# A change to a kernel

A Trainium2 kernel in raw Bass. Each change is traced through the code before it is run; then its result is given, and at the end why.

## The inputs

From the reference program:

~~~python
kernel_name = 'mk_adj_resnorm_d2_adj_r2_60d248'
~~~

The reference program's inputs, by name, type and shape:

~~~text
x: float32 [32, 256, 128]
adj: float32 [32, 256, 256]
L0_gnn_w_se: float32 [3, 128]
L0_gnn_b_se: float32 [3]
L0_gnn_conv1_w: float32 [128, 128, 1]
L0_gnn_bn1_g: float32 [128]
L0_gnn_bn1_b: float32 [128]
L0_gnn_bn1_m: float32 [128]
L0_gnn_bn1_v: float32 [128]
L0_gnn_conv2_w: float32 [128, 128, 17]
L0_gnn_bn2_g: float32 [128]
L0_gnn_bn2_b: float32 [128]
L0_gnn_bn2_m: float32 [128]
L0_gnn_bn2_v: float32 [128]
L0_gnn_w_msg: float32 [128, 128]
L0_gnn_b_msg: float32 [128]
L0_gnn_w_ih: float32 [384, 256]
L0_gnn_b_ih: float32 [384]
L0_gnn_w_hh: float32 [384, 128]
L0_gnn_b_hh: float32 [384]
L1_gnn_eps: float32 [1]
L1_gnn_W1: float32 [128, 256]
L1_gnn_b1: float32 [256]
L1_gnn_W2: float32 [256, 128]
L1_gnn_b2: float32 [128]
~~~

## The kernel

This version passes the check below. Parts that the changes do not touch are left out, as marked.

~~~python
import concourse.bass as bass
from concourse import mybir
from contextlib import ExitStack
import numpy as np
B, N, D = 32, 256, 128
TAPS = 17
HID = 256
NSE = 3
EPS = 1e-5
GB = 4
GROUPS = B // GB
P = 128
PAR = N // P
T = N // PAR
PAIRS = GB // 2
COLS = GB * N
PC = COLS // PAIRS
BLK = PC // P
PAD = (TAPS // 2) // PAR
TL = T + 2 * PAD
NM, NP_, NR = (TAPS + 1) // 2, (TAPS + 1) // 2, TAPS // 2
# ... lines 22 to 30 left out
NFACT = NSE + 2
QW = 32
MSGW = P + 4
MSG_BANKS = ((0, 3), (3, 6), (6, 8))
def laid_out(a):
# ... lines 36 to 40 left out
    vec = np.stack(bn + list(f["L0_gnn_b_ih"].reshape(3, P)) + list(f["L0_gnn_b_hh"].reshape(3, P))
                   + list(f["L1_gnn_b1"].reshape(2, P)) + [np.repeat(f["L1_gnn_eps"], P)], axis=1)
    o["first"] = np.concatenate([vec, f["L0_gnn_conv1_w"][:, :, 0].T], axis=1)
    o["conv2"] = f["L0_gnn_conv2_w"].transpose(1, 2, 0)
# ... lines 45 to 54 stand in the diff
    fp32 = mybir.dt.float32
# ... lines 56 to 59 left out
    adj_v = t["adj"].rearrange("g m b r q n -> g m (b r q n)")
    out_v = out.rearrange("(g h b) (t r) d -> g h t b (r d)", h=PAIRS, b=GB // PAIRS, r=PAR)
    ctx = ExitStack()
    with ctx:
        def sb(name, shape, dt=fp32):
            return ctx.enter_context(nc.sbuf_tensor(name, shape, dt))
        def sem(name):
            return ctx.enter_context(nc.semaphore(name))
        ident_w = sb("ident_w", [P, P])
        ident = ident_w[:, :]
# ... lines 70 to 84 stand in the diff
        bn = sb("bn", [P, 6])
        gbias = sb("gbias", [P, 4])
        minus_half = sb("minus_half", [P, BLK])
# ... lines 88 to 92 left out
        xv = [sb(f"xv{i}", [P, COLS]) for i in range(2)]
        xh = [sb(f"xh{i}", [P, COLS], f32r) for i in range(2)]
        xl = [sb(f"xl{i}", [P, COLS], f32r) for i in range(2)]
        fact = sb("fact", [P, PAR * GB, 2, NFACT])
# ... lines 97 to 108 stand in the diff
        dv = sb("dv", [P, 2, GB, TL])
        sth = sb("sth", [P, 3, GB, TL], f32r)
        stl = sb("stl", [P, 3, GB, TL], f32r)
        usum = sb("usum", [P, GB, PAR, T])
        pre = usum
        xch = sb("xch", [P, GB, PAR, T], f32r)
        xcl = sb("xcl", [P, GB, PAR, T], f32r)
        gbuf = sb("gbuf", [P, 3, PAIRS, PC])
        tr, tz, ghn = (gbuf[:, i, :, :] for i in range(3))
        gwork = sb("gwork", [P, 2, PAIRS, PC])
        nn, xw = gwork[:, 0, :, :], gwork[:, 1, :, :]
# ... lines 120 to 126 stand in the diff
        hid = tail[:, 0:HID // P * COLS].rearrange("p (h f n) -> p h f n", h=PAIRS, f=HID // P)
        ot = tail[:, HID // P * COLS:].rearrange("p (h k d) -> p h k d", h=PAIRS, k=BLK)
# ... lines 129 to 131 left out
        fb = [ctx.enter_context(nc.psum_tensor(f"front{i}", [P, PC], fp32)) for i in range(2)]
        bb = [ctx.enter_context(nc.psum_tensor(f"back{i}", [P, PC], fp32)) for i in range(3)]
        cb = [ctx.enter_context(nc.psum_tensor(f"conv{i}", [P, PC], fp32)) for i in range(3)]
        count = {}
        def stage(name, per_group):
            count[name] = (sem(name), per_group)
            return name
        X_LOADED = stage("x_loaded", 16)
        ADJ_LOADED = stage("adj_loaded", 16)
        STORED = [stage(f"out{h}_stored", 16) for h in range(PAIRS)]
# ... lines 142 to 151 left out
        PRE_READY = stage("pre_ready", 2)
# ... lines 153 to 159 stand in the diff
        FHI_READY = stage("factors_high_ready", 1)
        FLO_READY = stage("factors_low_ready", 1)
# ... lines 162 to 177 stand in the diff
        R_FULL = stage("gate_r_full", 2)
# ... lines 179 to 192 left out
        STATS = [stage(f"stats{k}_ready", 2) for k in (1, 2)]
# ... lines 194 to 202 stand in the diff
        W1_FULL = stage("w1_full", 4)
        HID_READY = stage("hid_ready", 4)
        W2_FULL = stage("w2_full", 2)
        V_READY = stage("v_ready", 2)
        OT_READY = stage("out_ready", 2)
        consts_loaded = sem("consts_loaded")
        first_loaded = sem("first_loaded")
        x_pair0_loaded = sem("x_pair0_loaded")
# ... lines 211 to 216 stand in the diff
        bn_var_ready = sem("bn_var_ready")
        bn_rsqrt_ready = sem("bn_rsqrt_ready")
        bn_ready = sem("bn_ready")
        prep_chain = sem("prep_chain")
        tap_sums = sem("tap_sums")
        w_high = sem("w_high")
        w_low = sem("w_low")
        def wait(eng, name, g, j):
            s, per = count[name]
            v = g * per + j
            if not (isinstance(v, int) and v <= 0):
                eng.wait_ge(s, v)
        def done(ins, name):
            s, per = count[name]
            ins.then_inc(s, 16 if per == 16 else 1)
        def blocks(ap):
            return ap.rearrange("p (k c) -> p k c", c=P)
        def msg_bank(k):
# ... lines 235 to 241 stand in the diff
            return ap.bitcast(fp32)
        def cols(h):
            return slice(h * PC, (h + 1) * PC)
        WHOLE = "whole"
        LAST_ITEMS = ((0, WHOLE), (1, 0), (1, 1))
        def halved(c):
            return c in (0, 1)
        def item(h, c):
            return h + (c if halved(c) else 0)
        def part(c):
            return slice(c * N, (c + 1) * N) if halved(c) else slice(0, PC)
        def part_cols(h, c):
            return slice(h * PC + part(c).start, h * PC + part(c).stop)
        def part_blocks(c):
            return range(c * BLK // 2, (c + 1) * BLK // 2) if halved(c) else range(BLK)
# ... lines 257 to 264 left out
        def bank(kind, h, c, k=0):
            if c is None:
                n = {"gate": 4 * h + k, "y": Y_TILE + h, "agg": AGG_TILE + h, "hid": HID_TILE + 2 * h + k,
                     "out": OUT_TILE + h}[kind]
                return bb[n % 3][:, part(c)]
            return LAST_BANKS[LAST_TILES.index((kind, item(h, c), k)) % 8][:, part(c)]
# ... lines 271 to 279 left out
        block = ctx.enter_context(nc.Block())
        @block.sync
# ... lines 282 to 289 stand in the diff
                dst = out_v[g, h, :, c:c + 1, :] if halved(c) else out_v[g, h, :, :, :]
                done(sp.dma_start(dst, ot[:, h, q, :].rearrange("p (b r) d -> p b (r d)", r=PAR)), STORED[h])
            def prologue():
                sp.dma_start(first_w[:, :], t["first"]).then_inc(first_loaded, 16)
                sp.dma_start(xv[0][:, cols(0)], x_v[0, :, cols(0)]).then_inc(x_pair0_loaded, 16)
# ... lines 295 to 316 stand in the diff
                wait(sp, STORED[0], g, 16)
                wait(sp, STORED[1], g, 32)
            run(sp, prologue, steady, last)
        @block.gpsimd
        def _(pool):
# ... lines 322 to 328 left out
            def rsqrt(k, g, h, c=None):
                q = slice(part_blocks(c).start, part_blocks(c).stop)
                wait(pool, VE[k], g, item(h, c) + 1)
                done(pool.tensor_tensor(rstd[:, k, h, q], rstd[:, k, h, q], minus_half[:, q], ALU.pow), RSTD[k])
            def residual(g, u, h, c=None):
# ... lines 334 to 359 stand in the diff
                pool.memset(three[:, :], 3.0)
                pool.memset(h1[:, :, :, :], 0.0).then_inc(pads_zeroed, 1)
                pool.memset(dv[:, :, :, :], 0.0).then_inc(pads_zeroed, 1)
                pool.memset(full(facthl[:, :, :, :]), 0.0).then_inc(factors_set, 1)
                pool.memset(fact[:, :, :, :], 1.0).then_inc(factors_set, 1)
                pool.wait_ge(exponent_set, 1)
                pool.wait_ge(bn_var_ready, 1)
                pool.tensor_tensor(rs[:, :], rs[:, :], minus_half[:, 0:2], ALU.pow).then_inc(bn_rsqrt_ready, 1)
# ... lines 368 to 398 stand in the diff
                rsqrt(0, g, 0, WHOLE)
# ... lines 400 to 407 stand in the diff
        @block.scalar
        def _(act):
            def high(dst, src, name):
                done(act.activation(dst, src, ACT.Copy), name)
# ... lines 412 to 415 left out
            def h1_out(g, h):
# ... lines 417 to 420 left out
                done(act.activation(h1[:, 2 * h:2 * h + 2, :, PAD:PAD + T].rearrange("p b r t -> p (b r) t"),
                                    blocks(cb[h][:, :]), ACT.Relu, bias=bn[:, 2:3], scale=bn[:, 0:1]), H1_READY)
            def factors_out(g):
                wait(act, FT_FULL, g, 1)
                done(act.activation(factT[:, :, :].rearrange("p s n -> p (s n)"), fb[0][:, :], ACT.Copy), FT_READY)
            def exps(g, b):
# ... lines 427 to 445 stand in the diff
            def gates(g, h, c=None):
                wait(act, HN_FULL, g, item(h, c) + 1)
                done(act.activation(ghn[:, h, part(c)], bank("gate", h, c, 1), ACT.Identity,
                                    bias=gbias[:, 2:3], scale=0.5), GHN_READY)
                wait(act, R_FULL, g, item(h, c) + 1)
                done(act.activation(tr[:, h, part(c)], bank("gate", h, c, 0), ACT.Tanh,
                                    bias=gbias[:, 0:1], scale=0.5), TR_READY)
                wait(act, Z_FULL, g, item(h, c) + 1)
                done(act.activation(tz[:, h, part(c)], bank("gate", h, c, 2), ACT.Tanh,
                                    bias=gbias[:, 1:2], scale=0.5), TZ_READY)
                wait(act, TZ_READY, g, item(h, c) + 1)
                done(act.activation(xw[:, h, part(c)], tz[:, h, part(c)], ACT.Identity, bias=three[:, 0:1]), XW_READY)
                act.activation(tz[:, h, part(c)], tz[:, h, part(c)], ACT.Identity, bias=one[:, 0:1], scale=-1.0)
                wait(act, T2_READY, g, item(h, c) + 1)
# ... lines 460 to 463 left out
            def h_high(g, h, c=None):
                wait(act, AGG_FULL, g, item(h, c) + 1)
                high(hh[:, h, part(c)], bank("agg", h, c), HH_READY)
            def hidden(g, h, c=None):
                for f in range(2):
                    wait(act, W1_FULL, g, 2 * item(h, c) + f + 1)
                    done(act.activation(hid[:, h, f, part(c)], bank("hid", h, c, f), ACT.Relu,
                                        bias=vec[:, B1 + f:B1 + f + 1]), HID_READY)
            def prologue():
# ... lines 473 to 485 left out
                for k in (3, 6):
                    act.wait_ge(tap_sums, k // 3 + 1)
# ... lines 488 to 503 stand in the diff
                xconv_high(0, 0)
                nmp_high(0, 0)
# ... lines 506 to 525 stand in the diff
                h_high(gb, 1)
# ... lines 527 to 537 stand in the diff
                nmp_high(gm, 0)
# ... lines 539 to 557 stand in the diff
                    hidden(g, h, c)
            run(act, prologue, steady, last)
        @block.vector
        def _(dve):
            def low(dst, src, hi, name):
                done(dve.tensor_tensor(dst, src, full(hi), ALU.subtract), name)
# ... lines 564 to 566 left out
            def split(g, st):
                src = (h1[:, :, 1, :], dv[:, 0, :, :], dv[:, 1, :, :])[st]
                if st == 0:
                    wait(dve, H1_READY, g, 2)
                else:
                    wait(dve, DV_READY, g, st)
                wait(dve, CONV_FULL[st], g - 1, 1)
# ... lines 574 to 589 stand in the diff
            def factors(g):
                wait(dve, S_READY, g, 3)
                s = fact[:, :, 0, 1:1 + NSE]
                done(dve.scalar_tensor_tensor(halfsq[:, :, :], s, -0.5, s, ALU.mult, ALU.mult), SSQ_READY)
# ... lines 594 to 600 left out
                done(dve.tensor_copy(sides(0, 0), fact[:, :, :, :]), FHI_READY)
                wait(dve, FHI_READY, g, 1)
# ... lines 603 to 615 stand in the diff
            def shared_sum(g, u, par):
                wait(dve, CONV_FULL[0], g, 1)
                xs = xv[u][:, :].rearrange("p (b r t) -> p b r t", b=GB, r=PAR)
                m = cb[0][:, :].rearrange("p (b t) -> p b t", t=T)
# ... lines 620 to 631 left out
            def gates(g, u, h, c=None):
                wait(dve, GHN_READY, g, item(h, c) + 1)
                wait(dve, TR_READY, g, item(h, c) + 1)
                done(dve.scalar_tensor_tensor(ghn[:, h, part(c)], tr[:, h, part(c)], 1.0, ghn[:, h, part(c)],
                                              ALU.add, ALU.mult), T1_READY)
                wait(dve, IN_FULL, g, item(h, c) + 1)
                wait(dve, T1_READY, g, item(h, c) + 1)
                done(dve.tensor_tensor(ghn[:, h, part(c)], bank("gate", h, c, 3), ghn[:, h, part(c)], ALU.add), T2_READY)
            def gates_end(g, h, c=None):
                wait(dve, N_READY, g, item(h, c) + 1)
                done(dve.tensor_tensor(tr[:, h, part(c)], tz[:, h, part(c)], nn[:, h, part(c)], ALU.mult), F_READY)
                wait(dve, XWX_READY, g, item(h, c) + 1)
                wait(dve, F_READY, g, item(h, c) + 1)
                done(dve.tensor_tensor(tr[:, h, part(c)], tr[:, h, part(c)], xw[:, h, part(c)], ALU.add), Y2_READY)
            def norm_stats(k, g, h, c, src):
                q0, q1 = part_blocks(c).start, part_blocks(c).stop
# ... lines 648 to 651 left out
                wait(dve, STATS[k], g, item(h, c) + 1)
                done(dve.tensor_scalar(rstd[:, k, h, q0:q1], stats[:, k, h, q0:q1, 2], 1.0 / D, (4 * EPS, EPS)[k],
                                       ALU.mult, ALU.add), VE[k])
            def norm_apply(k, g, h, c, src, dst, ready):
                wait(dve, RSTD[k], g, item(h, c) + 1)
# ... lines 657 to 660 left out
            def y_block(h, c):
                tile, q0 = bank("y", h, c), part_blocks(c).start
                return lambda a, b: tile[:, (a - q0) * P:(b - q0) * P]
            def out_block(h):
                return lambda a, b: ot[:, h, a:b, :].rearrange("p q d -> p (q d)")
            def y_stats(g, h, c=None):
                wait(dve, Y_FULL, g, item(h, c) + 1)
# ... lines 668 to 684 stand in the diff
                norm_apply(1, g, h, c, out_block(h), lambda q: ot[:, h, q, :], OT_READY)
            def prologue():
                n = [0]
                def link(ins):
                    n[0] += 1
                    ins.then_inc(prep_chain, 1)
                    dve.wait_ge(prep_chain, n[0])
                def w_low_part(dst, src, hi, k):
                    dve.wait_ge(w_high, k)
                    dve.tensor_tensor(dst, src, full(hi), ALU.subtract).then_inc(w_low, 1)
                dve.wait_ge(first_loaded, 16)
                dve.tensor_scalar(rs[:, 0:1], vec[:, BN1_V:BN1_V + 1], EPS, None, ALU.add)
                dve.tensor_scalar(rs[:, 1:2], vec[:, BN2_V:BN2_V + 1], EPS, None, ALU.add).then_inc(bn_var_ready, 1)
                w_low_part(wl[:, 0, :], c1raw, wh[:, 0, :], 1)
                dve.wait_ge(bn_rsqrt_ready, 1)
                for k in range(2):
# ... lines 701 to 703 left out
                    ins = dve.tensor_tensor(bn[:, c + 2:c + 3], vec[:, 4 * k + 1:4 * k + 2], bn[:, c + 1:c + 2], ALU.subtract)
                ins.then_inc(bn_ready, 1)
# ... lines 706 to 708 left out
                link(dve.tensor_tensor(gbias[:, 0:3], vec[:, BIH:BIH + 3], vec[:, BHH:BHH + 3], ALU.add))
                link(dve.tensor_scalar(gbias[:, 0:2], gbias[:, 0:2], 0.5, None, ALU.mult))
                dve.tensor_scalar(gbias[:, 2:3], vec[:, BHH + 2:BHH + 3], 0.5, None, ALU.mult)
# ... lines 712 to 717 stand in the diff
                    ins = dve.tensor_tensor(msum[:, k:k + n, :], c2raw[:, 2 * k:2 * (k + n):2, :],
                                            c2raw[:, 2 * k + 1:2 * (k + n):2, :], ALU.add)
                    if n < 3:
                        ins = dve.tensor_copy(msum[:, NM - 1, :], c2raw[:, TAPS - 1, :])
                    ins.then_inc(tap_sums, 1)
                w_low_part(wl[:, S_M:S_M + 3, :], msum[:, 0:3, :], wh[:, S_M:S_M + 3, :], 2)
                split(0, 0)
# ... lines 725 to 748 stand in the diff
                w_low_part(w1l[:, :], w1raw, w1h[:, :], 8)
                nmp_low(0, 0)
                nmp_low(0, 1)
                split(1, 0)
                xconv_low(0, 0)
                pre_sum(0, 1)
                split(1, 1)
                xconv_low(0, 1)
# ... lines 757 to 766 stand in the diff
                gates(gb, 1 - u, 1)
                y_stats(gb, 0)
# ... lines 769 to 801 stand in the diff
                    xconv_low(gm, 1)
                    nmp_low(gm, 1)
                    out_apply(gb, 1)
            def last(g, u):
# ... lines 806 to 808 left out
                y_stats(g, 0, WHOLE)
                gates_end(g, 1, 0)
                gates(g, u, 1, 1)
                y_apply(g, 0, WHOLE)
# ... lines 813 to 823 stand in the diff
                out_stats(g, 1, 0)
                out_stats(g, 1, 1)
                for h, c in LAST_ITEMS:
                    out_apply(g, h, c)
            run(dve, prologue, steady, last)
        @block.tensor
        def _(pe):
            def products(bank, terms, first=True, last=True):
                todo = [(a, b) for (ah, al, bh, bl) in terms for (a, b) in ((ah, bh), (ah, bl), (al, bh))]
                for k, (a, b) in enumerate(todo):
                    ins = pe.matmul(bank, a, b, start=first and k == 0, stop=last and k == len(todo) - 1)
                return ins
# ... lines 836 to 838 left out
            def taps(g, st, k0, k1):
                n = (NM, NP_, NR)[st]
                if k0 == 0:
                    wait(pe, ST_READY[st], g, 1)
                    if st == 2:
                        wait(pe, S_READY, g, 3)
                    else:
                        wait(pe, H1_READY, g, st + 1)
                bank = cb[st][:, :].rearrange("p (b t) -> p b t", t=T)
                for k in range(k0, k1):
                    ins = products(bank, [weights("MAB"[st], k) + (sth[:, st, :, k:k + T], stl[:, st, :, k:k + T])],
                                   first=k == 0, last=k == n - 1)
                if k1 == n:
                    done(ins, CONV_FULL[st])
            def conv1(g, u, h):
                wait(pe, U_READY, g - 1, 2) if h == 0 else wait(pe, XSUM_READY, g - 1, 1)
                wait(pe, XL_READY, g, h + 1)
# ... lines 856 to 873 stand in the diff
                        o = (s * PAR + r) * P
                        ins = pe.transpose(fb[0][:, o:o + P], full(a), ident)
                done(ins, FT_FULL)
            def distances(g, b):
# ... lines 878 to 881 left out
                k = slice(b * QW, (b + 1) * QW)
                for rm in range(PAR):
                    ins = pe.matmul(fb[b % 2][:, rm * N:(rm + 1) * N], factT[k, 0, rm * P:(rm + 1) * P],
                                    factT[k, 1, :], start=True, stop=True)
# ... lines 886 to 899 stand in the diff
# ... lines 900 to 902 left out
                r, hn, z, inn = (bank("gate", h, c, k) for k in range(4))
# ... lines 904 to 910 left out
                if i == 0:
                    wait(pe, V_READY, g - 1, 2)
# ... lines 913 to 926 left out
            def y_transpose(g, h, c=None):
# ... lines 928 to 933 left out
# ... lines 934 to 950 stand in the diff
                    if c is None:
                        wait(pe, ((XN_READY, HL_READY), (HL_READY, HID_READY))[h][f], g, 2 - f)
                    else:
                        wait(pe, ((GHN_READY, TZ_READY), (T2_READY, XN_READY), (HL_READY, HL_READY))[i][f], g,
                             ((3, 3), (3, 2), (1, 2))[i][f])
                    wait(pe, HL_READY, g, i + 1)
                    done(products(bank("hid", h, c, f),
                                  [(w1h[:, f * P:(f + 1) * P], w1l[:, f * P:(f + 1) * P],
                                    hh[:, h, part(c)], hl[:, h, part(c)])]), W1_FULL)
            def mlp2(g, h, c=None):
                i = item(h, c)
# ... lines 962 to 971 stand in the diff
# ... lines 972 to 975 left out
                taps(0, M, 0, 3)
# ... lines 977 to 982 stand in the diff
                pe.wait_ge(w_low, 5)
                taps(0, A, 0, 2)
# ... lines 985 to 998 left out
                taps(0, B_, 4, 5)
                conv1(1, 1, 1)
                nmp(0, 1)
                taps(0, B_, 5, NR)
# ... lines 1003 to 1010 stand in the diff
                y_transpose(gb, 0)
                taps(gm, M, 7, NM)
                taps(gm, A, 0, 3)
                y_transpose(gb, 1)
# ... lines 1015 to 1024 stand in the diff
                taps(gm, B_, 1, 2)
                mlp1(gb, 1)
                mlp2(gb, 0)
                taps(gm, B_, 2, 3)
# ... lines 1029 to 1040 left out
            def last(g, u):
                gates(g, u, 0, WHOLE)
                gates(g, u, 1, 0)
                y_transpose(g, 0, WHOLE)
                gates(g, u, 1, 1)
# ... lines 1046 to 1052 stand in the diff
                mlp1(g, 1, 1)
# ... lines 1054 to 1074 left out
~~~

## The check

Each version is built for the chip and then run in the instruction-level simulator with its race detector on. The run must end, and the outputs must be finite and agree with the reference within bounds. A version can fail by a data race, a semaphore race, a deadlock, NaN or inf, wrong values, a read of memory that it has not written, or a refusal by the build. The simulator fills memory that was never written with NaN and refuses most reads of bytes that still belong to an earlier tile.

## Change 1, to the kernel above

~~~diff
--- before.py
+++ after.py
@@ -45,10 +45,11 @@
     ih = f["L0_gnn_w_ih"].reshape(3, P, 2, P).transpose(3, 2, 0, 1)
     hh = f["L0_gnn_w_hh"].reshape(3, P, P).transpose(2, 0, 1)
     o["gates"] = np.concatenate([hh, ih[:, 1], ih[:, 0]], axis=1)
-    o["later"] = np.concatenate([f["L0_gnn_w_msg"].T, f["L0_gnn_w_se"].T, np.zeros((P, 1), np.float32),
-                                 np.tile(f["L0_gnn_b_se"], (P, 1)), np.zeros((P, 1), np.float32), f["L1_gnn_W1"],
-                                 f["L1_gnn_W2"].reshape(2, P, D).transpose(1, 0, 2).reshape(P, 2 * D),
-                                 np.tile(f["L0_gnn_b_msg"], (P, 1)), np.tile(f["L1_gnn_b2"], (P, 1))], axis=1)
+    o["later"] = np.concatenate([f["L0_gnn_w_msg"].T, f["L0_gnn_w_se"].T, np.zeros((P, 1), np.float32), f["L1_gnn_W1"],
+                                 f["L1_gnn_W2"].reshape(2, P, D).transpose(1, 0, 2).reshape(P, 2 * D)], axis=1)
+    brow = np.concatenate([f["L0_gnn_b_msg"], f["L0_gnn_b_se"], np.zeros((1,), np.float32)])
+    row = np.concatenate([np.tile(brow, 3), np.tile(f["L1_gnn_b2"], BLK)])
+    o["rows"] = np.concatenate([np.array([[0.0], [-1.0]], np.float32), np.tile(row, (2, 1))], axis=1)
     o["consts"] = np.eye(P, dtype=np.float32)
     return {n: np.ascontiguousarray(v) for n, v in o.items()}
 def gnn_kernel(nc, t, out):
@@ -70,15 +71,15 @@
         first_w = sb("first_w", [P, NVEC + P])
         vec = first_w[:, 0:NVEC]
         c1raw = first_w[:, NVEC:NVEC + P]
-        W1_AT = MSGW + 4
+        W1_AT = MSGW
         W2_AT = W1_AT + HID
-        later_w = sb("later_w", [P, W2_AT + 2 * D + 2 * P])
+        later_w = sb("later_w", [P, W2_AT + 2 * D])
         wmsg_se = later_w[:, 0:MSGW]
-        bse = later_w[:, MSGW:MSGW + NSE]
         w1raw = later_w[:, W1_AT:W1_AT + HID]
         w2 = later_w[:, W2_AT:W2_AT + 2 * D].rearrange("p (f d) -> p f d", d=D)
-        bmsg = later_w[:, W2_AT + 2 * D:W2_AT + 2 * D + P]
-        b2bc = later_w[:, W2_AT + 2 * D + P:W2_AT + 2 * D + 2 * P]
+        rows = sb("rows", [2, 1 + 3 * MSGW + PC])
+        brow = sb("brow", [2, 3 * MSGW + PC], f32r)
+        ones = sb("ones", [2, P], f32r)
         rs = sb("rs", [P, 2])
         one = sb("one", [P, 1])
         three = sb("three", [P, 1])
@@ -97,12 +98,9 @@
         halfsq = sb("halfsq", [P, PAR * GB, NSE])
         facthl = sb("facthl", [P, 2, PAR * GB, QW], f32r)
         factT = sb("factT", [P, 2, N], f32r)
-        msgh = sb("msgh", [P, PAIRS, BLK, D], f32r)
-        msgl = sb("msgl", [P, PAIRS, BLK, D], f32r)
-        adjT = sb("adjT", [P, GB, PAR, N])
+        msg = sb("msg", [P, PAR, GB, D])
+        adjT = [sb(f"adjT{i}", [P, GB, PAR, N]) for i in range(2)]
         amat = sb("amat", [P, GB, PAR, N])
-        mh = sb("mh", [P, GB, PAR, N], f32r)
-        ml = sb("ml", [P, GB, PAR, N], f32r)
         nmph = sb("nmph", [P, COLS], f32r)
         nmpl = sb("nmpl", [P, COLS], f32r)
         h1 = sb("h1", [P, GB, PAR, TL])
@@ -120,7 +118,6 @@
         stats = sb("stats", [P, 2, PAIRS, BLK, 3])
         rstd = sb("rstd", [P, 2, PAIRS, BLK])
         xn = sb("xn", [P, PAIRS, BLK, D])
-        msg = xn
         hh = sb("hh", [P, PAIRS, PC], f32r)
         hl = sb("hl", [P, PAIRS, PC], f32r)
         tail = sb("tail", [P, (HID // P + 1) * COLS])
@@ -153,7 +150,6 @@
         XCH_READY = stage("xconv_high_ready", 2)
         XCL_READY = stage("xconv_low_ready", 2)
         MSG_FULL = stage("msg_full", 3)
-        MSUM_READY = stage("msg_sum_ready", 3)
         S_READY = stage("se_ready", 3)
         SSQ_READY = stage("se_square_ready", 1)
         U_SE_READY = stage("se_norm_ready", 1)
@@ -162,16 +158,11 @@
         FACT_READY = stage("factors_ready", 1)
         FT_FULL = stage("factors_transposed_full", 1)
         FT_READY = stage("factors_transposed_ready", 1)
-        MSGH_READY = stage("msg_high_ready", 2)
-        MSG_READY = stage("msg_ready", 2)
+        MSG_READY = stage("msg_ready", 3)
         DIST_FULL = stage("dist_full", 4)
         E_READY = stage("exp_ready", 4)
         A_READY = stage("a_ready", 4)
-        AH_READY = stage("a_high_ready", 4)
-        AL_READY = stage("a_low_ready", 4)
         ADJE_READY = stage("adjT_eps_ready", 4)
-        ADJH_READY = stage("adj_high_ready", 4)
-        ADJL_READY = stage("adj_low_ready", 4)
         NMP_FULL = stage("nmp_full", 2)
         NH_READY = stage("nmp_high_ready", 2)
         NL_READY = stage("nmp_low_ready", 2)
@@ -194,9 +185,6 @@
         VE = [stage(f"var_eps{k}_ready", 2) for k in (1, 2)]
         RSTD = [stage(f"rstd{k}_ready", 2) for k in (1, 2)]
         XN_READY = stage("xn_ready", 2)
-        XNH_READY = stage("xn_high_ready", 2)
-        XNL_READY = stage("xn_low_ready", 2)
-        XNB_READY = stage("xnb_ready", 2)
         AGG_FULL = stage("agg_full", 2)
         HH_READY = stage("h_high_ready", 2)
         HL_READY = stage("h_low_ready", 2)
@@ -211,6 +199,9 @@
         conv2_loaded = sem("conv2_loaded")
         gates_loaded = sem("gates_loaded")
         later_loaded = sem("later_loaded")
+        rows_loaded = sem("rows_loaded")
+        rows_high = sem("rows_high")
+        rows_ready = sem("rows_ready")
         exponent_set = sem("exponent_set")
         pads_zeroed = sem("pads_zeroed")
         factors_set = sem("factors_set")
@@ -235,7 +226,7 @@
             q0, q1 = MSG_BANKS[k]
             b = fb[k] if k < 2 else cb[2]
             return b[:, 0:(q1 - q0) * MSGW].rearrange("p (q c) -> p q c", c=MSGW)
-        msg_blocks = msg[:, :, :, :].rearrange("p h k d -> p (h k) d")
+        msg_blocks = msg[:, :, :, :].rearrange("p r b d -> p (r b) d")
         def flat(ap):
             return ap.rearrange("p b r n -> p (b r n)")
         def full(ap):
@@ -282,8 +273,8 @@
         def _(sp):
             def load_x(g, u):
                 done(sp.dma_start(xv[u][:, :], x_v[g, :, :]), X_LOADED)
-            def load_adj(g):
-                done(sp.dma_start(flat(adjT[:, :, :, :]), adj_v[g, :, :]), ADJ_LOADED)
+            def load_adj(g, u):
+                done(sp.dma_start(flat(adjT[u][:, :, :, :]), adj_v[g, :, :]), ADJ_LOADED)
             def store(g, h, c=None):
                 wait(sp, OT_READY, g, item(h, c) + 1)
                 q = slice(part_blocks(c).start, part_blocks(c).stop)
@@ -295,22 +286,23 @@
                 done(sp.dma_start(xv[0][:, cols(1)], x_v[0, :, cols(1)]), X_LOADED)
                 sp.dma_start(c2raw, t["conv2"]).then_inc(conv2_loaded, 16)
                 sp.dma_start(later_w[:, :], t["later"]).then_inc(later_loaded, 16)
-                load_adj(0)
+                sp.dma_start(rows[:, :], t["rows"]).then_inc(rows_loaded, 16)
+                load_adj(0, 0)
                 sp.dma_start(graw, t["gates"]).then_inc(gates_loaded, 16)
                 wait(sp, X_LOADED, 0, 16)
                 load_x(1, 1)
-                wait(sp, ADJL_READY, 0, 4)
-                load_adj(1)
+                wait(sp, A_READY, 0, 1)
+                load_adj(1, 1)
             def steady(s, u, front):
                 gb = s - 1
                 if front:
                     wait(sp, XWX_READY, gb, 2)
                     load_x(s + 1, 1 - u)
+                    wait(sp, AGG_FULL, gb, 2)
+                    wait(sp, A_READY, s, 1)
+                    load_adj(s + 1, 1 - u)
                 store(gb, 0)
                 store(gb, 1)
-                if front:
-                    wait(sp, ADJL_READY, s, 4)
-                    load_adj(s + 1)
             def last(g, u):
                 for h, c in LAST_ITEMS:
                     store(g, h, c)
@@ -334,26 +326,16 @@
                 wait(pool, XW_READY, g, item(h, c) + 1)
                 done(pool.tensor_tensor(xw[:, h, part(c)], xw[:, h, part(c)], xv[u][:, part_cols(h, c)], ALU.mult),
                      XWX_READY)
-            def add_b2(g, h, c=None):
-                q = slice(part_blocks(c).start, part_blocks(c).stop)
-                wait(pool, XN_READY, g, item(h, c) + 1)
-                wait(pool, STORED[h], g - 1, 16)
-                done(pool.tensor_tensor(ot[:, h, q, :], xn[:, h, q, :],
-                                        b2bc.unsqueeze(1).to_broadcast([P, len(part_blocks(c)), D]), ALU.add), XNB_READY)
-            def mask(g, b):
+            def mask(g, u, b):
                 wait(pool, E_READY, g, b + 1)
                 wait(pool, ADJ_LOADED, g, 16)
-                done(pool.tensor_tensor(amat[:, b, :, :], amat[:, b, :, :], adjT[:, b, :, :], ALU.mult),
+                done(pool.tensor_tensor(amat[:, b, :, :], amat[:, b, :, :], adjT[u][:, b, :, :], ALU.mult),
                      A_READY)
-            def add_diagonal(g, b):
-                a = adjT[:, b, :, :].rearrange("p r n -> p (r n)")
+            def add_diagonal(g, u, b):
+                a = adjT[u][:, b, :, :].rearrange("p r n -> p (r n)")
                 dg = bass.AP(a.tensor, a.offset, [a.ap[0], [N + P, PAR], [1, P]])
                 wait(pool, A_READY, g, b + 1)
                 done(pool.tensor_tensor(dg, dg, diag[:, :].unsqueeze(1).to_broadcast([P, PAR, P]), ALU.add), ADJE_READY)
-            def adj_low(g, b):
-                wait(pool, ADJH_READY, g, b + 1)
-                done(pool.tensor_tensor(ml[:, b, :, :], adjT[:, b, :, :], full(mh[:, b, :, :]), ALU.subtract),
-                     ADJL_READY)
             def prologue():
                 pool.memset(minus_half[:, :], -0.5).then_inc(exponent_set, 1)
                 pool.memset(one[:, :], 1.0)
@@ -368,31 +350,25 @@
                 pool.wait_ge(pads_zeroed, 2)
                 differences(0)
                 for b in range(GB):
-                    mask(0, b)
+                    mask(0, 0, b)
                 pool.wait_ge(bn_ready, 3)
                 for b in range(GB):
-                    add_diagonal(0, b)
+                    add_diagonal(0, 0, b)
                 differences(1)
-                for b in range(GB):
-                    adj_low(0, b)
             def steady(s, u, front):
                 gb, gm = s - 1, s
                 residual(gb, 1 - u, 0)
                 residual(gb, 1 - u, 1)
                 rsqrt(0, gb, 0)
                 rsqrt(0, gb, 1)
-                add_b2(gb, 0)
-                add_b2(gb, 1)
                 for b in range(GB):
-                    mask(gm, b)
+                    mask(gm, u, b)
                 rsqrt(1, gb, 0)
                 rsqrt(1, gb, 1)
-                for b in range(GB):
-                    add_diagonal(gm, b)
                 if front:
                     differences(s + 1)
                 for b in range(GB):
-                    adj_low(gm, b)
+                    add_diagonal(gm, u, b)
             def last(g, u):
                 residual(g, u, 0, WHOLE)
                 residual(g, u, 1, 0)
@@ -400,8 +376,6 @@
                 residual(g, u, 1, 1)
                 rsqrt(0, g, 1, 0)
                 rsqrt(0, g, 1, 1)
-                for h, c in LAST_ITEMS:
-                    add_b2(g, h, c)
                 for h, c in LAST_ITEMS:
                     rsqrt(1, g, h, c)
             run(pool, prologue, steady, last)
@@ -427,19 +401,11 @@
                 wait(act, DIST_FULL, g, b + 1)
                 done(act.activation(amat[:, b, :, :].rearrange("p r n -> p (r n)"), fb[b % 2][:, :], ACT.Exp,
                                     scale=2.0), E_READY)
-            def msg_high(g, h):
-                wait(act, MSUM_READY, g, h + 2)
-                done(act.activation(msgh[:, h, :, :], msg[:, h, :, :], ACT.Relu), MSGH_READY)
-            def a_high(g, b):
-                wait(act, A_READY, g, b + 1)
-                high(mh[:, b, :, :], amat[:, b, :, :], AH_READY)
-            def adj_high(g, b):
-                wait(act, NMP_FULL, g, b // 2 + 1)
-                wait(act, ADJE_READY, g, b + 1)
-                high(mh[:, b, :, :], adjT[:, b, :, :], ADJH_READY)
-            def xn_high(g, h, c=None):
-                wait(act, XN_READY, g, item(h, c) + 1)
-                high(hh[:, h, part(c)], xn[:, h, :, :].rearrange("p k d -> p (k d)")[:, part(c)], XNH_READY)
+            def msg_out(g, k):
+                q0, q1 = MSG_BANKS[k]
+                wait(act, MSG_FULL, g, k + 1)
+                wait(act, NMP_FULL, g - 1, 2)
+                done(act.activation(msg_blocks[:, q0:q1, :], msg_bank(k)[:, :, 0:D], ACT.Relu), MSG_READY)
             def nmp_high(g, h):
                 wait(act, NMP_FULL, g, h + 1)
                 high(nmph[:, cols(h)], fb[h][:, :], NH_READY)
@@ -488,16 +454,12 @@
                     act.activation(wh[:, S_M + k:S_M + k + 3, :], msum[:, k:k + 3, :], ACT.Copy).then_inc(w_high, 1)
                 act.activation(wh[:, S_A:S_A + NP_, :], c2raw[:, 0:TAPS:2, :], ACT.Copy).then_inc(w_high, 1)
                 act.activation(wh[:, S_B:S_B + NR, :], c2raw[:, 1:TAPS:2, :], ACT.Copy).then_inc(w_high, 1)
-                msg_high(0, 0)
-                msg_high(0, 1)
+                for k in range(3):
+                    msg_out(0, k)
                 factors_out(0)
                 for b in range(GB):
                     exps(0, b)
-                a_high(0, 0)
-                a_high(0, 1)
                 x_high(1, 1)
-                a_high(0, 2)
-                a_high(0, 3)
                 act.wait_ge(gates_loaded, 16)
                 act.activation(wh[:, S_GATE:S_GATE + 9, :], graw, ACT.Copy).then_inc(w_high, 1)
                 act.activation(w1h[:, :], w1raw, ACT.Copy).then_inc(w_high, 1)
@@ -506,20 +468,16 @@
                 h1_out(1, 0)
                 h1_out(1, 1)
                 nmp_high(0, 1)
-                for b in range(GB):
-                    adj_high(0, b)
                 xconv_high(0, 1)
             def steady(s, u, front):
                 gb, gm, gf = s - 1, s, s + 1
-                msg_high(gm, 0)
-                msg_high(gm, 1)
+                for k in range(3):
+                    msg_out(gm, k)
                 gates(gb, 0)
                 factors_out(gm)
                 gates(gb, 1)
                 if front:
                     x_high(gf, 1 - u)
-                xn_high(gb, 0)
-                xn_high(gb, 1)
                 exps(gm, 0)
                 exps(gm, 1)
                 h_high(gb, 0)
@@ -527,11 +485,7 @@
                 exps(gm, 2)
                 exps(gm, 3)
                 hidden(gb, 0)
-                a_high(gm, 0)
-                a_high(gm, 1)
                 hidden(gb, 1)
-                a_high(gm, 2)
-                a_high(gm, 3)
                 xconv_high(gm, 0)
                 if front:
                     h1_out(gf, 0)
@@ -539,19 +493,13 @@
                 if front:
                     h1_out(gf, 1)
                     nmp_high(gm, 1)
-                    for b in range(GB):
-                        adj_high(gm, b)
                     xconv_high(gm, 1)
                 else:
                     xconv_high(gm, 1)
                     nmp_high(gm, 1)
-                    for b in range(GB):
-                        adj_high(gm, b)
             def last(g, u):
                 for h, c in LAST_ITEMS:
                     gates(g, h, c)
-                for h, c in LAST_ITEMS:
-                    xn_high(g, h, c)
                 for h, c in LAST_ITEMS:
                     h_high(g, h, c)
                 for h, c in LAST_ITEMS:
@@ -574,16 +522,11 @@
                 done(dve.tensor_copy(sth[:, st, :, :], src), STH_READY)
                 wait(dve, STH_READY, g, st + 1)
                 low(stl[:, st, :, :], src, sth[:, st, :, :], ST_READY[st])
-            def messages(g, k):
+            def embed_out(g, k):
                 q0, q1 = MSG_BANKS[k]
-                m = msg_bank(k)
-                wait(dve, MSG_FULL, g, k + 1)
-                wait(dve, NMP_FULL, g - 1, 2)
-                done(dve.tensor_tensor(msg_blocks[:, q0:q1, :], m[:, :, 0:D],
-                                       bmsg.unsqueeze(1).to_broadcast([P, q1 - q0, D]), ALU.add), MSUM_READY)
-                done(dve.tensor_tensor(fact[:, q0:q1, :, 1:1 + NSE],
-                                       m[:, :, D:D + NSE].unsqueeze(2).to_broadcast([P, q1 - q0, 2, NSE]),
-                                       bse.unsqueeze(1).unsqueeze(1).to_broadcast([P, q1 - q0, 2, NSE]), ALU.add), S_READY)
+                wait(dve, MSG_READY, g, k + 1)
+                done(dve.tensor_copy(fact[:, q0:q1, :, 1:1 + NSE],
+                                     msg_bank(k)[:, :, D:D + NSE].unsqueeze(2).to_broadcast([P, q1 - q0, 2, NSE])), S_READY)
             def sides(at, step):
                 a = facthl[:, 0, :, at:at + NFACT]
                 return bass.AP(a.tensor, a.offset, [a.ap[0], a.ap[1], [PAR * GB * QW + step, 2], [1, NFACT]])
@@ -603,13 +546,6 @@
                 done(dve.tensor_tensor(sides(NFACT, NFACT), fact[:, :, :, :], full(sides(0, 0)), ALU.subtract),
                      FLO_READY)
                 done(dve.tensor_copy(sides(2 * NFACT, -NFACT), full(sides(0, 0))), FACT_READY)
-            def msg_low(g, h):
-                wait(dve, MSGH_READY, g, h + 1)
-                done(dve.scalar_tensor_tensor(msgl[:, h, :, :], msg[:, h, :, :], 0.0, full(msgh[:, h, :, :]),
-                                              ALU.max, ALU.subtract), MSG_READY)
-            def a_low(g, b):
-                wait(dve, AH_READY, g, b + 1)
-                low(ml[:, b, :, :], amat[:, b, :, :], mh[:, b, :, :], AL_READY)
             def nmp_low(g, h):
                 wait(dve, NH_READY, g, h + 1)
                 low(nmpl[:, cols(h)], fb[h][:, :], nmph[:, cols(h)], NL_READY)
@@ -668,17 +604,15 @@
                 norm_stats(0, g, h, c, y_block(h, c))
             def y_apply(g, h, c=None):
                 norm_apply(0, g, h, c, y_block(h, c), lambda q: xn[:, h, q, :], XN_READY)
-            def xn_low(g, h, c=None):
-                wait(dve, XNH_READY, g, item(h, c) + 1)
-                low(hl[:, h, part(c)], xn[:, h, :, :].rearrange("p k d -> p (k d)")[:, part(c)], hh[:, h, part(c)], XNL_READY)
             def h_low(g, h, c=None):
                 wait(dve, HH_READY, g, item(h, c) + 1)
                 low(hl[:, h, part(c)], bank("agg", h, c), hh[:, h, part(c)], HL_READY)
             def out_stats(g, h, c=None):
                 wait(dve, W2_FULL, g, item(h, c) + 1)
-                wait(dve, XNB_READY, g, item(h, c) + 1)
+                wait(dve, STORED[h], g - 1, 16)
                 row = ot[:, h, :, :].rearrange("p k d -> p (k d)")[:, part(c)]
-                done(dve.tensor_tensor(row, bank("out", h, c), row, ALU.add), V_READY)
+                xrow = xn[:, h, :, :].rearrange("p k d -> p (k d)")[:, part(c)]
+                done(dve.tensor_tensor(row, bank("out", h, c), xrow, ALU.add), V_READY)
                 wait(dve, V_READY, g, item(h, c) + 1)
                 norm_stats(1, g, h, c, out_block(h))
             def out_apply(g, h, c=None):
@@ -712,6 +646,12 @@
                 dve.tensor_copy(gbias[:, 3:4], vec[:, BIH + 2:BIH + 3]).then_inc(bn_ready, 1)
                 dve.scalar_tensor_tensor(diag[:, :], ident, vec[:, EPS1:EPS1 + 1], ident,
                                          ALU.mult, ALU.add).then_inc(bn_ready, 1)
+                dve.tensor_copy(ones[:, :], one[0:2, 0:1].to_broadcast([2, P]))
+                dve.wait_ge(rows_loaded, 16)
+                dve.tensor_copy(brow[:, :], rows[:, 1:]).then_inc(rows_high, 1)
+                dve.wait_ge(rows_high, 1)
+                dve.scalar_tensor_tensor(brow[:, :], full(brow[:, :]), rows[:, 0:1], rows[:, 1:],
+                                         ALU.mult, ALU.add).then_inc(rows_ready, 1)
                 dve.wait_ge(conv2_loaded, 16)
                 for k in range(0, NM, 3):
                     n = min(3, NM - 1 - k)
@@ -725,24 +665,17 @@
                 w_low_part(wl[:, S_M + 3:S_M + 6, :], msum[:, 3:6, :], wh[:, S_M + 3:S_M + 6, :], 3)
                 w_low_part(wl[:, S_M + 6:S_M + NM, :], msum[:, 6:NM, :], wh[:, S_M + 6:S_M + NM, :], 4)
                 w_low_part(wl[:, S_A:S_A + NP_, :], c2raw[:, 0:TAPS:2, :], wh[:, S_A:S_A + NP_, :], 5)
-                dve.wait_ge(later_loaded, 16)
                 dve.wait_ge(factors_set, 2)
                 for k in range(3):
-                    messages(0, k)
+                    embed_out(0, k)
                 factors(0)
                 split(0, 1)
-                msg_low(0, 0)
-                msg_low(0, 1)
                 split(0, 2)
                 w_low_part(wl[:, S_B:S_B + NR, :], c2raw[:, 1:TAPS:2, :], wh[:, S_B:S_B + NR, :], 6)
                 shared_sum(0, 0, 0)
                 shared_sum(0, 0, 1)
-                a_low(0, 0)
-                a_low(0, 1)
                 x_low(1, 1, 0)
                 x_low(1, 1, 1)
-                a_low(0, 2)
-                a_low(0, 3)
                 pre_sum(0, 0)
                 dve.wait_ge(gates_loaded, 16)
                 w_low_part(wl[:, S_GATE:S_GATE + 9, :], graw, wh[:, S_GATE:S_GATE + 9, :], 7)
@@ -757,10 +690,8 @@
             def steady(s, u, front):
                 gb, gm, gf = s - 1, s, s + 1
                 for k in range(3):
-                    messages(gm, k)
+                    embed_out(gm, k)
                 factors(gm)
-                msg_low(gm, 0)
-                msg_low(gm, 1)
                 split(gm, 2)
                 gates(gb, 1 - u, 0)
                 gates_end(gb, 0)
@@ -769,33 +700,27 @@
                 gates_end(gb, 1)
                 y_apply(gb, 0)
                 y_stats(gb, 1)
-                xn_low(gb, 0)
                 y_apply(gb, 1)
                 shared_sum(gm, u, 0)
-                xn_low(gb, 1)
                 shared_sum(gm, u, 1)
                 h_low(gb, 0)
                 h_low(gb, 1)
                 if front:
                     x_low(gf, 1 - u, 0)
                     x_low(gf, 1 - u, 1)
-                a_low(gm, 0)
-                a_low(gm, 1)
                 pre_sum(gm, 0)
                 out_stats(gb, 0)
-                a_low(gm, 2)
-                a_low(gm, 3)
                 xconv_low(gm, 0)
                 out_stats(gb, 1)
                 nmp_low(gm, 0)
                 if front:
+                    split(gf, 0)
                     out_apply(gb, 0)
                     nmp_low(gm, 1)
-                    split(gf, 0)
-                    out_apply(gb, 1)
                     pre_sum(gm, 1)
                     split(gf, 1)
                     xconv_low(gm, 1)
+                    out_apply(gb, 1)
                 else:
                     pre_sum(gm, 1)
                     out_apply(gb, 0)
@@ -813,11 +738,8 @@
                 gates_end(g, 1, 1)
                 y_stats(g, 1, 0)
                 y_stats(g, 1, 1)
-                xn_low(g, 0, WHOLE)
                 y_apply(g, 1, 0)
                 y_apply(g, 1, 1)
-                xn_low(g, 1, 0)
-                xn_low(g, 1, 1)
                 for h, c in LAST_ITEMS:
                     h_low(g, h, c)
                 out_stats(g, 0, WHOLE)
@@ -856,18 +778,23 @@
                 done(products(cb[h][:, :], [weights("conv1", 0) + (xh[u][:, cols(h)], xl[u][:, cols(h)])]), C1_FULL)
             def messages(g, u):
                 wait(pe, XL_READY, g, 2)
+                wait(pe, MSG_READY, g - 1, 3)
+                wait(pe, S_READY, g - 1, 3)
                 for k, (q0, q1) in enumerate(MSG_BANKS):
                     if k < 2:
                         wait(pe, NL_READY, g - 1, k + 1)
                     else:
                         wait(pe, XSUM_READY, g - 1, 2)
                     m = msg_bank(k)
+                    n = (q1 - q0) * MSGW
+                    pe.matmul(m.rearrange("p q c -> p (q c)"), ones[:, :], brow[:, 0:n], start=True, stop=False)
                     for q in range(q0, q1):
                         c = (q % GB * PAR + q // GB) * P
-                        ins = pe.matmul(m[:, q - q0, :], xv[u][:, c:c + P], wmsg_se, start=True, stop=True)
+                        ins = pe.matmul(m[:, q - q0, :], xv[u][:, c:c + P], wmsg_se, start=False, stop=q == q1 - 1)
                     done(ins, MSG_FULL)
             def factors(g):
                 wait(pe, FACT_READY, g, 1)
+                wait(pe, MSG_READY, g, 3)
                 for s in range(2):
                     for r in range(PAR):
                         a = facthl[:, s, r * GB:(r + 1) * GB, :].rearrange("p b c -> p (b c)")
@@ -886,14 +813,16 @@
                 done(ins, DIST_FULL)
             def gather(tile, c, lhs, rhs):
                 for k, b in enumerate((c,) if halved(c) else range(2)):
-                    ins = products(tile[:, k * N:(k + 1) * N], [lhs(b, rm) + rhs(b, rm) for rm in range(PAR)])
+                    for rm in range(PAR):
+                        ins = pe.matmul(tile[:, k * N:(k + 1) * N], lhs(b, rm), rhs(b, rm), start=rm == 0,
+                                        stop=rm == PAR - 1)
                 return ins
             def nmp(g, h):
                 wait(pe, E_READY, g, h + 3)
-                wait(pe, MSG_READY, g, 2)
-                wait(pe, AL_READY, g, 2 * h + 2)
-                done(gather(fb[h], None, lambda b, rm: (msgh[:, rm, 2 * h + b, :], msgl[:, rm, 2 * h + b, :]),
-                            lambda b, rm: (mh[:, 2 * h + b, rm, :], ml[:, 2 * h + b, rm, :])), NMP_FULL)
+                wait(pe, MSG_READY, g, 3)
+                wait(pe, A_READY, g, 2 * h + 2)
+                done(gather(fb[h], None, lambda b, rm: msg[:, rm, 2 * h + b, :],
+                            lambda b, rm: amat[:, 2 * h + b, rm, :]), NMP_FULL)
             def gates(g, u, h, c=None):
                 n = part_cols(h, c)
                 xx = (xh[u][:, n], xl[u][:, n])
@@ -934,17 +863,16 @@
                 for k, q in enumerate(part_blocks(c)):
                     ins = pe.transpose(bank("y", h, c)[:, k * P:(k + 1) * P], tr[:, h, q * P:(q + 1) * P], ident)
                 done(ins, Y_FULL)
-            def aggregate(g, h, c=None):
+            def aggregate(g, u, h, c=None):
                 i = item(h, c)
                 if c is not None:
                     wait(pe, (T2_READY, XN_READY, TR_READY)[i], g, (2, 1, 3)[i])
                 elif h == 0:
                     wait(pe, T2_READY, g, 2)
-                wait(pe, XNL_READY, g, i + 1)
-                wait(pe, ADJL_READY, g, 2 * h + 2)
-                block = lambda b, rm: slice((2 * b + rm) * P, (2 * b + rm + 1) * P)
-                done(gather(bank("agg", h, c), c, lambda b, rm: (hh[:, h, block(b, rm)], hl[:, h, block(b, rm)]),
-                            lambda b, rm: (mh[:, 2 * h + b, rm, :], ml[:, 2 * h + b, rm, :])), AGG_FULL)
+                wait(pe, XN_READY, g, i + 1)
+                wait(pe, ADJE_READY, g, 2 * h + 2)
+                done(gather(bank("agg", h, c), c, lambda b, rm: xn[:, h, PAR * b + rm, :],
+                            lambda b, rm: adjT[u][:, 2 * h + b, rm, :]), AGG_FULL)
             def mlp1(g, h, c=None):
                 i = item(h, c)
                 for f in range(2):
@@ -962,10 +890,13 @@
                 wait(pe, HID_READY, g, 2 * i + 2)
                 if c is not None:
                     wait(pe, (XN_READY, HL_READY, HID_READY)[i], g, (3, 3, 1)[i])
+                n = part(c).stop - part(c).start
+                pe.matmul(bank("out", h, c), ones[:, :], brow[:, 3 * MSGW:3 * MSGW + n], start=True, stop=False)
                 for k, q in enumerate(part_blocks(c)):
                     for f in range(2):
                         ins = pe.matmul(bank("out", h, c)[:, k * P:(k + 1) * P], hid[:, h, f, q * P:(q + 1) * P],
-                                        w2[:, f, :], start=f == 0, stop=f == 1)
+                                        w2[:, f, :], start=False,
+                                        stop=f == 1 and k == len(part_blocks(c)) - 1)
                 done(ins, W2_FULL)
             M, A, B_ = 0, 1, 2
             def prologue():
@@ -977,6 +908,7 @@
                 pe.wait_ge(w_low, 3)
                 taps(0, M, 3, 6)
                 pe.wait_ge(later_loaded, 16)
+                pe.wait_ge(rows_ready, 1)
                 messages(0, 0)
                 pe.wait_ge(w_low, 4)
                 taps(0, M, 6, NM)
@@ -1003,8 +935,8 @@
                 pe.wait_ge(w_low, 8)
             def steady(s, u, front):
                 gb, gm, gf, ub = s - 1, s, s + 1, 1 - u
+                taps(gm, M, 0, 7)
                 messages(gm, u)
-                taps(gm, M, 0, 7)
                 gates(gb, ub, 0)
                 factors(gm)
                 gates(gb, ub, 1)
@@ -1015,10 +947,10 @@
                 taps(gm, A, 3, 8)
                 distances(gm, 0)
                 distances(gm, 1)
-                aggregate(gb, 0)
+                aggregate(gb, ub, 0)
                 taps(gm, A, 8, NP_)
                 taps(gm, B_, 0, 1)
-                aggregate(gb, 1)
+                aggregate(gb, ub, 1)
                 distances(gm, 2)
                 distances(gm, 3)
                 mlp1(gb, 0)
@@ -1046,7 +978,7 @@
                 y_transpose(g, 1, 0)
                 y_transpose(g, 1, 1)
                 for h, c in LAST_ITEMS:
-                    aggregate(g, h, c)
+                    aggregate(g, u, h, c)
                 mlp1(g, 0, WHOLE)
                 mlp1(g, 1, 0)
                 mlp2(g, 0, WHOLE)
~~~

### Trace

1. Hunks in order.
- Host data: `later` loses its bias blocks, and a new `rows` [2, 1+396+512] carries the message, SE and b2 biases.
- Buffers: `later_w` narrows; `rows`, `brow`, `ones` are added; `msgh/msgl` become `msg`, `adjT` becomes two, `mh/ml` go, and `msg` is no longer `xn`.
- Stages: MSUM, MSGH, AH, AL, ADJH, ADJL and XNH/XNL/XNB go; MSG_READY becomes 3 per group; three row semaphores arrive.
- SP: `load_adj` takes a slot, and its waits become AGG_FULL and A_READY.
- Pool: `add_b2` and `adj_low` go; `add_diagonal` moves after `differences`.
- ACT: `msg_out` replaces the splits.
- DVE: `embed_out` replaces `messages`; `out_stats` adds `xn`; rows prep is added; `split(gf, 0)` and `out_apply` move.
- PE: K=2 bias matmuls, unsplit `gather`, new waits, and taps M before messages.

2. Shapes. `brow` on the host is 128+3+1 = 132 = MSGW; three copies give 396, and b2 tiled by BLK=4 gives 512 = PC. Width is 1+396+512 on both sides. `later` is 132+256+256 = 644 = `W2_AT + 2 * D`. SBUF per partition: 24576+1040 bytes go; 4096 (`msg`), 8192 (second `adjT`), 3636, 3632 and 512 come. The total falls.

3. Does the two-row bias come out right? The first copy rounds both rows to f32r. After `rows_high`, the second op gives row 0 as 0·hi+row, rounded again to hi, and row 1 as −hi+row, the low part. The in-place pattern is identical for input and output. Ones times both rows sums hi+lo, which is the bias.

4. Who writes `one` before `ones` copies it? `pool.memset(one[:, :], 1.0)` carries no increment, but the later Pool `pow` increments `bn_rsqrt_ready`, and DVE waits for that before its bn loop, ahead of this line. Each Q7 core runs its share in order and completion needs all eight cores, so the memset has landed. PE waits `rows_ready`, set on a later DVE instruction than the `ones` write.

5. PSUM accumulation. In `messages`, the bias matmul has `start=True` over n=396 columns (1584 bytes, one bank; 264 columns for k=2), then each block uses `start=False`. The Trainium skill's PSUM page says the first matmul clears the bank's bits and sets those of its own columns, so each block adds to its bias. Middle blocks lack `stop`, and the page says that flag has no observable effect. `mlp2` follows the same pattern with n=512 or 256 on its own bank.

6. Message banks. ACT reads bank k after MSG_FULL k+1; DVE reads it after MSG_READY k+1, so the two never share a bank at one time. Next writers: `factors` on fb[0] waits FACT_READY and MSG_READY 3; distances on fb[1] come later; taps B on cb[2] wait S_READY 3, after `embed_out`. Next-group `messages` waits NL_READY, XSUM_READY, MSG_READY and S_READY. `msg` itself is overwritten only after `wait(act, NMP_FULL, g - 1, 2)`. Covered.

7. The removed DVE `later_loaded` wait: does `w1l` read unloaded bytes? PE waits `later_loaded` before `messages(0, 0)`; ACT's `msg_out` waits MSG_FULL and precedes the `w1h` copy; DVE waits `w_high` 8. The chain holds.

8. `adjT`. For s=1, u=1, the load of group 2 goes into slot 0, which held group 0. `wait(sp, AGG_FULL, gb, 2)` means both aggregates of group 0 have read it, and PE had waited ADJE_READY, which follows the masks. Group 1 is in slot 1 and untouched. ADJ_LOADED: could load s+1 satisfy a wait for s? A_READY s,1 is set after mask 0 saw the full value 16(s+1); masks 1 to 3 wait on a value already reached. The prologue does the same with A_READY 0,1.

9. `amat`. `exps(gm, b)` overwrites it after ACT has waited NMP_FULL for the previous group in `msg_out`. The mask is in place after E_READY; nmp waits A_READY 2h+2. Indices: `msg[:, rm, 2h+b]` matches q = r·4+b, with column block b·2+r in `xv`.

10. `xn` is now read by PE. `y_apply` of the next group writes it: can aggregate still be reading? DVE ran `h_low` of the previous group, waiting HH_READY, which ACT sets after AGG_FULL. Ordered. `out_stats` reads it on DVE itself, with a V_READY wait. `ot` is written only after `wait(dve, STORED[h], g - 1, 16)`, which moved over from Pool.

11. `hh/hl`: `h_high(g)` overwrites what mlp1(g−1) read. ACT's `hidden(g-1)` waited all W1_FULL, and mlp1 had waited HL_READY, so DVE's read of `hh` is done as well; `h_low` follows HH_READY.

12. Rotating back banks. Agg 0 sits where gate tile 7 was, covered by T2_READY 2; agg 1 sits where y 0 was, covered by XN_READY. In `last`, aggregate waits (T2 2, XN 1, TR 3) plus XN i+1 fit the reuse distance of eight if tiles are listed in issue order; the list itself is left out. The removed XNL wait covered y 0's bank for agg 1; `wait(pe, XN_READY, g, i + 1)` now stands in its place.

13. Cycles? `split(gf, 0)` now precedes `nmp_low(gm, 1)`. It needs H1_READY gf 2, and ACT's `h1_out(gf, 1)` comes before `nmp_high(gm, 1)`. conv1(gf, 1) needs XSUM 1, from the already issued `pre_sum(gm, 0)`; the prologue puts it before nmp 1, while steady's PE lines there are left out. Its `sth` overwrite waits CONV_FULL[0] of gm. Taps M first in steady needs ST_READY, supplied in the previous trip, and H1_READY guards cb[0]. Pool `differences(s+1)` follows `rsqrt(1, gb, 1)`, whose `out_stats` is earlier on DVE. SP waits on AGG_FULL gb and A_READY s, neither of which needs store(gb). Prologue `rows_ready` depends on the rows DMA, which SP issues without blocking, and on DVE's waits ahead of it, which need ACT, Pool and other loads but nothing from PE. No cycle appears.

14. Operands: fp32 matmuls of `msg`×`amat` and `xn`×`adjT` are at most 256 columns into PSUM. DVE takes one PSUM input in `out_stats` and in `embed_out`. All start at partition 0.

15. Nothing printed fails. The riskiest new access is the early `adjT` reload, closed by `wait(sp, AGG_FULL, gb, 2)`. Left-out PE lines and the mixed f32r/fp32 accumulation leave some doubt; a pass is forecast.

Verdict before the run: it passes the check (chance of passing: 80 in 100).

### Result

The version passed the check. It also gave the right result on a Trainium2 chip.

## Why change 1 passed

A near version failed with a data race:

~~~text
PsumBankConflict: PSUM bank conflict (core 0): Activation READ(front0) and the earlier DVE READ(front0) both use PSUM bank 0, partitions 0-31, and nothing orders them: the earlier instruction is DVE instruction #30 and engine Activation is only synchronized with DVE instructions through #27.
Prior Instruction I-1074 : DVE TensorCopy wait:S[msg_full]>=1 out=[dt.float32@fact_set+1:[[80, 128], [5, 6], [1, 3]]] in=[dt.float32@front0_set+128:[[512, 128], [132, 3], [0, 2], [1, 3]]]  update:S[se_ready]++1
[cut]
~~~

From that version to this one:

~~~diff
--- before.py
+++ after.py
@@ -292,5 +292,5 @@
                 wait(sp, X_LOADED, 0, 16)
                 load_x(1, 1)
-                wait(sp, ADJ_LOADED, 0, 16)
+                wait(sp, A_READY, 0, 1)
                 load_adj(1, 1)
             def steady(s, u, front):
@@ -300,4 +300,5 @@
                     load_x(s + 1, 1 - u)
                     wait(sp, AGG_FULL, gb, 2)
+                    wait(sp, A_READY, s, 1)
                     load_adj(s + 1, 1 - u)
                 store(gb, 0)
@@ -524,5 +525,5 @@
             def embed_out(g, k):
                 q0, q1 = MSG_BANKS[k]
-                wait(dve, MSG_FULL, g, k + 1)
+                wait(dve, MSG_READY, g, k + 1)
                 done(dve.tensor_copy(fact[:, q0:q1, :, 1:1 + NSE],
                                      msg_bank(k)[:, :, D:D + NSE].unsqueeze(2).to_broadcast([P, q1 - q0, 2, NSE])), S_READY)
~~~

The easiest place to break is the message bank, which now has two readers on different engines. ACT's `msg_out` reads columns 0 to D of `msg_bank(k)`, and DVE's `embed_out` reads the NSE columns after them, in the same bank and partitions.

The PSUM page of the Trainium skill counts ScalarE and VectorE reads of one bank and quadrant as a collision even at disjoint columns. `wait(dve, MSG_READY, g, k + 1)` keeps them apart: MSG_READY is incremented by the ACT instruction that reads bank k, so DVE starts only after that read has completed.

The near version had `wait(dve, MSG_FULL, g, k + 1)`, so both engines were released by the same PE increment. Its message names that pair: a DVE TensorCopy with `wait:S[msg_full]>=1` reading front0 at offset 128, and an Activation READ of front0, with nothing ordering them.

The near version also lacked the SP waits on A_READY before `load_adj`. With `wait(sp, A_READY, s, 1)`, mask 0 of group s has seen the full ADJ_LOADED count before the next load can add to it. The message does not show what their absence would do, and it was not run alone; in the prologue `wait(sp, ADJ_LOADED, 0, 16)` already ordered the next load's increments after the counted ones.

The trace in hindsight. The forecast was right. Step 6 decided it: DVE reads bank k after MSG_READY k+1, "so the two never share a bank at one time", which is the pair the near version's message names. Step 8 closed the other differing lines, the A_READY waits before `load_adj`, correctly.

Recounted: 132 = MSGW, 396, 644, and 25616 bytes removed against 20068 added; all agree.

Step 12 rests in part on the left-out bank list, and step 13 on left-out PE lines of `steady`. The pass settles both for the simulator, and the mixed f32r/fp32 accumulation doubt too. The run on the chip also gave the right result.

To carry over. When work on one PSUM bank is divided between ScalarE and VectorE, check that one engine's read waits on the other's completion, even for disjoint columns; a shared wait on the producing matmul does not order them.
